# A change to a kernel

A Trainium2 kernel in raw Bass. Each change is traced through the code before it is run; then its result is given, and at the end why.

## The inputs

From the reference program:

~~~python
kernel_name = 'mk_flamingo_gated_d2_seqx_r4_c59b8e'
~~~

The reference program's inputs, by name, type and shape:

~~~text
x: float32 [8, 256, 256]
ctx_1024: float32 [8, 77, 256]
g_xattn: float32 [2]
g_ffn: float32 [2]
L0_ffn_W_r: float32 [256, 256]
L0_ffn_W_k: float32 [256, 256]
L0_ffn_W_v: float32 [256, 256]
L0_ffn_mu_r: float32 [256]
L0_ffn_mu_k: float32 [256]
L1_xattn_w_q: float32 [256, 256]
L1_xattn_b_q: float32 [256]
L1_xattn_w_kv: float32 [256, 512]
L1_xattn_b_kv: float32 [512]
L1_xattn_w_out: float32 [256, 256]
L1_xattn_b_out: float32 [256]
L1_ffn_Wg: float32 [8, 256]
L1_ffn_W1: float32 [8, 1024, 256]
L1_ffn_b1: float32 [8, 1024]
L1_ffn_Wo: float32 [256, 512]
L1_ffn_bo: float32 [256]
~~~

## The kernel

This version passes the check below. Parts that the changes do not touch are left out, as marked.

~~~python
from contextlib import ExitStack
import numpy as np
import concourse.bass as bass
from concourse import mybir
from concourse.alu_op_type import AluOpType as ALU
F32 = mybir.dt.float32
F32R = mybir.dt.float32r
BF16 = mybir.dt.bfloat16
U32 = mybir.dt.uint32
I32 = mybir.dt.int32
ACT = mybir.ActivationFunctionType
AX_X = mybir.AxisListType.X
P = 128
B, T, D = 8, 256, 256
KT = D // P
TT = T // P
C = 77
# ... lines 18 to 24 left out
IT = B // 2
EPS = 1e-5
CAP = B * T + P
TILES = (B * T * TOPK + E * (P - 1)) // P
IDLE = TILES - B * T * TOPK // P
SLOTS = E * CAP + IDLE * P
ROW = D + 16
WAYS = 3
TURNS = TILES // WAYS
assert TILES == WAYS * TURNS
EARLY = 2
assert WAYS * EARLY * P <= B * T * TOPK * (IT - 1) // IT - E * (P - 1)
QT = 4
CXB = 4
# ... lines 39 to 44 stand in the diff
        for one in s if isinstance(s, list) else [s]:
            eng.sem_inc(one, value)
def this(i, w):
    return WAYS * i + w + 1 + WAYS
def before(i, w):
    return WAYS * i + w + 1
def after(eng, sem, count):
    if count > 0:
        eng.wait_ge(sem, count)
def image(n):
    return 0 <= n < B
class Steps:
    def __init__(self, eng, sem, base):
        self.eng, self.sem, self.base, self.n = eng, sem, base, 0
# ... lines 59 to 63 left out
def build(nc, d, out):
    with ExitStack() as ctx:
# ... lines 66 to 73 left out
        w_r, w_k, w_v, w_q, w_out = (sb(n, [P, KT, D]) for n in ("w_r", "w_k", "w_v", "w_q", "w_out"))
        w_kv = sb("w_kv", [P, KT, 2 * D])
# ... lines 76 to 79 left out
        chan = sb("chan", [P, 4, KT])
        rows = sb("rows", [P, 3, D])
        gates = sb("gates", [P, 4])
        tg = sb("tg", [P, 4])
        half_tg = sb("half_tg", [P, 1])
        ident = sb("ident", [P, P])
        tri_ones16 = sb("tri_ones16", [P, 2, P], BF16)
        ident16 = sb("ident16", [P, P], BF16)
        headmask = sb("headmask", [P, 2])
        negsel16 = sb("negsel16", [P, 2 * KT, C], BF16)
        onesel = sb("onesel", [C, 2 * KT, QR])
# ... lines 91 to 96 left out
        table_in = sb("table_in", [P, 1])
# ... lines 98 to 101 left out
        cx = [sb(f"cx{k}", [C, D]) for k in range(CXB)]
        cxT = sb("cxT", [P, B, KT, C])
        aT = pair(sb, "aT", [P, KT, T])
        aTs = pair(sb, "aTs", [P, KT, T + 1])
        kT = pair(sb, "kT", [P, KT, C])
        vbd = pair(sb, "vbd", [C, H, QR])
# ... lines 108 to 114 left out
        ge = [lower[0:C, (2 * KT + u) * T:(2 * KT + u + 1) * T] for u in range(2)]
        gT = [lower[0:C, (2 * KT + 2 + u) * T:(2 * KT + 3 + u) * T] for u in range(2)]
        probs = b_1[0:C, E // 2:E, :].rearrange("p e f -> p (e f)").rearrange("p (c h t) -> p c h t", h=2, t=T)
# ... lines 118 to 122 left out
        half_power = sb("half_power", [P, TT])
# ... lines 124 to 133 left out
        meta = sb("meta", [P, IT, TOPK, 2 * TT, 2])
# ... lines 135 to 161 left out
        kbd = early_sb("kbd", [P, B, KT, 2, C])
        kbd16 = early_sb("kbd16", [P, B, KT, 2, C], BF16)
# ... lines 164 to 177 left out
        kv_spare = flat(w_kv[:, :, :])
        gate_h = [flat(a[:, :, :]) for a in (w_r, w_k, w_v)]
# ... lines 180 to 191 left out
        bank = [ctx.enter_context(nc.psum_tensor(f"bank{i}", [P, 512], F32)) for i in range(8)]
        gen, nums, dens, ring = bank[0:2], bank[2], bank[3], bank[4:8]
        slT_bank = [gen[0][:, 0:D], gen[1][:, 0:D], gen[0][:, D:2 * D]]
        hid = [ring[0:2], ring[2:4], [nums, dens]]
        sum_bank = [gen[0], gen[1], ring[2], ring[3]]
        out_bank = [nums, dens, ring[0], ring[1]]
        slots_dram = nc.dram_tensor("slots_dram", (SLOTS, ROW), F32, kind="Internal").ap()
        hidden_dram = nc.dram_tensor("hidden_dram", (TOPK * B * T + WAYS * P, F), F32, kind="Internal").ap()
        s_first, s_mid, s_small, s_w1, s_b1, s_const, s_tg, s_idle = (sem(n) for n in (
            "s_first", "s_mid", "s_small", "s_w1", "s_b1", "s_const", "s_tg", "s_idle"))
        x_in, cx_in = sems("x_in", B), sems("cx_in", B)
        var_ready, rstd_ready, z_ready, zT_ps, aT_ready = (sem(n) for n in (
            "var_ready", "rstd_ready", "z_ready", "zT_ps", "aT_ready"))
        h_ps, ge_ready, g_ready, k_ps, kT_ready, kbd_ready, o_ps, x1_done = (sem(n) for n in (
            "h_ps", "ge_ready", "g_ready", "k_ps", "kT_ready", "kbd_ready", "o_ps", "x1_done"))
        xk_ready, xr_ready, kk_ps, r_ps, rk_ready, ka_ready, th_ready, y_ps, yb_ready, x2_done = (sem(n) for n in (
            "xk_ready", "xr_ready", "kk_ps", "r_ps", "rk_ready", "ka_ready", "th_ready", "y_ps", "yb_ready", "x2_done"))
        q_ps, q16_ready, q_ready, v_ps, v_ready, s_ps, max_done, mT_ps, mT_ready = (sem(n) for n in (
            "q_ps", "q16_ready", "q_ready", "v_ps", "v_ready", "s_ps", "max_done", "mT_ps", "mT_ready"))
        st_ps, exp_done, den_ps, pv_done, rden_ready, num_ready, spread_ps, attT_ready, out_ps = (sem(n) for n in (
            "st_ps", "exp_done", "den_ps", "pv_done", "rden_ready", "num_ready", "spread_ps", "attT_ready", "out_ps"))
        bout_done, x3_done, var3_ready, rstd3_ready, z3_ready, z3T_ps, aT3_ready, lg_ps, lg_taken = (sem(n) for n in (
            "bout_done", "x3_done", "var3_ready", "rstd3_ready", "z3_ready", "z3T_ps", "aT3_ready", "lg_ps", "lg_taken"))
        dl_ready, el_ready, oh_ready, rank_ps, rank_taken, slot_ready, weights_ready = (sem(n) for n in (
            "dl_ready", "el_ready", "oh_ready", "rank_ps", "rank_taken", "slot_ready", "weights_ready"))
        sent_first, sent, meta_put = (pair(sem, n) for n in ("sent_first", "sent", "meta_put"))
        vec_step, pool_step = sem("vec_step"), sem("pool_step")
# ... lines 219 to 221 left out
        slT_ps, slT_ready, hh_ps, gate_ready, sig_ready, val_ready, gh_ready, number_ready, g_free = (sem(n) for n in (
            "slT_ps", "slT_ready", "hh_ps", "gate_ready", "sig_ready", "val_ready", "gh_ready", "number_ready", "g_free"))
# ... lines 224 to 226 left out
        w_o_hi_ready, w_o_lo_ready = sem("w_o_hi_ready"), sem("w_o_lo_ready")
        y_out_done = pair(sem, "y_out_done")
        s_init, s_clear = sem("s_init"), sem("s_clear")
        block = ctx.enter_context(nc.Block())
        def halves(a):
            return a[:, :].rearrange("p (k t) -> p k t", k=KT)
        def pad(eng, experts):
            eng.wait_ge(s_clear, CLEARED)
            eng.wait_ge(fill_ready, 1)
            for e in experts:
                at = eng.value_load(fill_i[0:1, e:e + 1], min_val=0, max_val=E * CAP - P)
                eng.dma_start(slots_dram[bass.ds(at, P), :], zeros[:, :]).then_inc(pad_done, 16)
        def quadrant(j):
            return slice(QR * j, QR * (j + 1))
# ... lines 241 to 247 stand in the diff
        @block.sync
        def _(sp):
            start(sp, *sl_in, *got_in, value=1)
            start(sp, *y_out_done, value=1)
            def load_x(n):
                sp.dma_start(xres[:, n, :, :], d["x"][n, :, :].rearrange("(t p) d -> p t d", p=P)).then_inc(x_in[n], 16)
            def load_context(n):
                sp.dma_start(cxT[:, n, :, :], d["ctxT"][n, :, :].rearrange("(k p) c -> p k c", p=P)).then_inc(cx_in[n], 16)
                sp.dma_start(cx[n % CXB][:, :], d["ctx"][n, :, :]).then_inc(cx_in[n], 16)
# ... lines 257 to 263 stand in the diff
            for n in range(CXB, B):
                after(sp, o_ps, n - CXB + 1)
                load_context(n)
            for t, n in ((w_q, "w_q"), (rows, "rows"), (ident16, "ident16"), (negsel16, "negsel"), (onesel, "onesel"),
                         (spread, "spread"), (w_out, "w_out"), (w_g, "w_g"), (tri_ones16, "tri_ones"), (iotas, "iotas"),
                         (tile_no, "tile_no"), (numbers, "numbers"), (meta, "meta"), (w_o, "w_o")):
                sp.dma_start(t[:], d[n]).then_inc(s_small, 16)
            for e in range(E):
                sp.dma_start(w_1[:, e, :, :], d["w_1"][e, :, :].rearrange("(k p) f -> p k f", p=P)).then_inc(s_w1, 16)
            sp.wait_ge(xr_ready, B)
            sp.wait_ge(xk_ready, B)
            sp.wait_ge(o_ps, B)
            sp.dma_start(b_1[:, 0:E // 2, :], d["b_1"][:, 0:E // 2, :]).then_inc(s_b1, 16)
            def load_slots(i):
# ... lines 278 to 285 left out
            sent_by(sp, sent_first, IT - 1)
            sent_by(sp, sent, IT - 1)
# ... lines 288 to 294 left out
            sent_by(sp, sent_first, IT)
            sent_by(sp, sent, IT)
# ... lines 297 to 315 left out
            with sp.Fori(0, IT - 2) as i:
# ... lines 317 to 322 left out
            for t in range(TT):
                load_hidden(IT - 1, TT + t)
            for i in range(IT - 2, IT):
                for u in range(2):
                    store(i, u)
            for u in range(2):
                sp.wait_ge(y_out_done[u], 1 + 16 * IT)
        @block.gpsimd
        def _(pool):
            start(pool, number_ready, g_free, value=WAYS)
            start(pool, sum_ready, value=QT)
            pool.memset(half_power[:, :], -0.5).then_inc(s_init, 1)
            for u in range(2):
                pool.memset(aTs[u][:, :, 0:1], 0.0).then_inc(s_init, 1)
            pool.memset(zeros[:, :], 0.0).then_inc(s_clear, 1)
            pool.wait_ge(s_init, 3)
            steps = Steps(pool, pool_step, 0)
            def inverse_deviation(q):
                u = q % 2
                after(pool, var_ready, q + 1)
                after(pool, z_ready, q - 1)
                steps.done(pool.tensor_scalar(shift[u][:, :], mv[u][:, :, 0], -1.0, None, ALU.mult))
                steps.done(pool.tensor_tensor(rstd[u][:, :], mv[u][:, :, 1], half_power[:, :], ALU.pow))
                steps.wait()
                pool.tensor_tensor(shift[u][:, :], shift[u][:, :], rstd[u][:, :], ALU.mult)\
                    .then_inc(rstd_ready, 1)
# ... lines 349 to 355 stand in the diff
                                                 kT[n % 2][:, k, :].unsqueeze(1).to_broadcast([P, 2, C]),
                                                 headmask[:, :].unsqueeze(2).to_broadcast([P, 2, C]), ALU.mult)
                ins.then_inc(kbd_ready, 1)
            def clear():
                for u in range(2):
                    pool.memset(vbd[u][:, :, :], 0.0).then_inc(s_clear, 1)
                    pool.memset(mx16[u][:, :, :], 0.0).then_inc(s_clear, 1)
                    pool.memset(z3own[u][:, :, D:ROW], 0.0).then_inc(s_clear, 1)
                    pool.memset(kaz[u][:, 1, D:ROW], 0.0).then_inc(s_clear, 1)
                pool.memset(ones_row[:, :], 1.0).then_inc(s_clear, 1)
            def idle_rows():
                pool.wait_ge(s_small, 16 * SMALL)
                pool.wait_ge(s_clear, CLEARED - 1)
                pool.tensor_copy(zeros[:, D:D + 1], numbers[:, 0:1]).then_inc(s_clear, 1)
# ... lines 370 to 379 left out
            def inverse_deviation3(n):
# ... lines 381 to 384 left out
                steps.done(pool.tensor_tensor(rstd3[u][:, :], mv3[u][:, :, 1], half_power[:, :], ALU.pow))
# ... lines 386 to 402 left out
                    pool.wait_ge(meta_put[u], TOPK * p + k + 1)
                    pool.tensor_tensor(carrier[:, 3 + u:4 + u], zeros[:, 0:1], zeros[:, 0:1], ALU.add)
                    for t in range(TT):
                        c = k * 2 * TT + TT * u + t
                        pool.indirect_dma_start(
                            out=slots_dram, out_offset=bass.IndirectOffsetOnAxis(ap=slot[p % 2][:, c:c + 1], axis=0),
                            in_=rows_u[:, t, :], in_offset=None).then_inc(counts[u], 16)
            def note(i, w):
                pool.wait_ge(sl_in[w], 1 + 16 * (i + 1))
                pool.wait_ge(gh_ready, before(i, w))
                pool.tensor_tensor(weight[:, w:w + 1], sl[w][:, D + 1:D + 2], zeros[:, 0:1], ALU.add)
                pool.tensor_scalar(number[w], sl[w][:, D:D + 1], numbers[:, 1 + w:2 + w], None,
                                   ALU.min).then_inc(number_ready, 1)
# ... lines 416 to 429 stand in the diff
                    inverse_deviation(2 * B + m + 2)
                if image(m):
                    output_shift(m)
                if image(m - 1):
                    inverse_deviation3(m - 1)
                for p in range(IT):
                    if m == 2 * p + 3:
                        scatter(p, 0)
                    if m == min(2 * p + 4, B + 1):
                        scatter(p, 1)
            for w in range(WAYS):
                note(0, w)
            def send(i, w):
# ... lines 443 to 456 left out
                send(i, 2)
                free(i, 1)
                note(i + 1, 1)
                send(i + 1, 0)
                free(i, 2)
                note(i + 1, 2)
                send(i + 1, 1)
            free(TURNS - 1, 0)
            send(TURNS - 1, 2)
            with pool.Fori(0, IT) as i:
                for q in range(QT):
                    pool.wait_ge(got_in[q], 1 + 16 * (i + 1))
                    pool.wait_ge(sumT_ps, QT * i + q + 1)
# ... lines 470 to 483 stand in the diff
                after(act, zT_ps, q - 1)
                for t in range(TT):
                    ins = act.activation(z[u][:, t, :], xres[:, n, t, :], ACT.Identity, scale=rstd[u][:, t:t + 1],
                                         bias=shift[u][:, t:t + 1])
                ins.then_inc(z_ready, 1)
            def transposed(q):
                u, n, stage = q % 2, q % B, q // B
                after(act, zT_ps, q + 1)
                if stage == 0:
                    after(act, h_ps, n - 1)
                elif stage == 1:
                    after(act, xr_ready, n - 1)
                    after(act, xk_ready, n - 1)
                elif n < 2:
                    after(act, h_ps, B - 1 + n)
                else:
                    after(act, q_ps, n - 1)
                dst = aTs[u][:, :, 1:T + 1] if stage == 1 else aT[u][:, :, :]
                act.activation(dst, halves(nums), ACT.Copy).then_inc(aT_ready, 1)
            def gelu(n):
                after(act, h_ps, n + 1)
                after(act, g_ready, n - 1)
                act.activation(ge[n % 2], ring[n % 2][0:C, 0:T], ACT.Gelu).then_inc(ge_ready, 1)
            def keys(n):
# ... lines 508 to 514 stand in the diff
                u = n % 2
                after(act, kk_ps, n + 1)
                after(act, y_ps, n - 1)
                act.activation(flat(ka[u]), ring[2 + u][:, :], ACT.Relu).then_inc(rk_ready, 1)
                act.wait_ge(rk_ready, n + 1)
                act.activation(flat(ka[u]), flat(ka[u]), ACT.Square).then_inc(ka_ready, 1)
            def receptance(n):
                u = n % 2
                after(act, r_ps, n + 1)
                after(act, x2_done, n - 1)
                act.activation(flat(th[u][:, :, :]), ring[u][:, :], ACT.Tanh, scale=0.5).then_inc(th_ready, 1)
            def queries(n, dst, ready):
                u = n % 2
                after(act, q_ps, n + 1)
# ... lines 529 to 531 left out
                for k in range(KT):
                    ins = act.activation(dst[u][:, k, :], gen[1][:, k * T:(k + 1) * T], ACT.Identity,
                                         bias=chan[:, 2, k:k + 1])
                ins.then_inc(ready, 1)
            def maxima(n):
                after(act, mT_ps, n + 1)
                after(act, st_ps, 8 * (n - 1))
                act.activation(mT[n % 2][:, :], nums[:, 0:T], ACT.Copy).then_inc(mT_ready, 1)
            def exponentials(n, k):
                for j in range(NQ):
# ... lines 542 to 544 left out
                    act.activation(flat(probs[:, NQ * k + j, :, :]), ring[j][0:C, :], ACT.Exp,
                                   scale=HD ** -0.5).then_inc(exp_done, 1)
            def router(p):
                after(act, dl_ready, p + 1)
                after(act, weights_ready, p)
                act.activation(el[:, :, :], dl[:, :, :], ACT.Exp).then_inc(el_ready, 1)
            def normalise3(n):
# ... lines 552 to 555 left out
                for t in range(TT):
                    ins = act.activation(z3[n % 4][:, t, 0:D], xres[:, n, t, :], ACT.Identity,
                                         scale=rstd3[u][:, t:t + 1], bias=shift3[u][:, t:t + 1])
                ins.then_inc(z3_ready, 1)
            def numerators(n):
                after(act, pv_done, KT * (n + 1))
                after(act, attT_ready, n)
                after(act, x2_done, B)
                act.activation(num, halves(nums), ACT.Copy).then_inc(num_ready, 1)
            def transposed3(n):
                after(act, z3T_ps, n + 1)
                after(act, lg_ps, n - 1)
                after(act, r_ps, B)
                act.activation(zc[n % 2][:, :, :], halves(gen[1]), ACT.Copy).then_inc(aT3_ready, 1)
            for s in range(STEPS):
                if s == 0:
                    table(ACT.Gelu)
                if image(s - 2):
# ... lines 574 to 594 stand in the diff
                    queries(m + 1, qT16, q16_ready)
                if image(m):
                    exponentials(m, 1)
                if image(m + 1):
                    queries(m + 1, qT, q_ready)
                if image(m + 2):
                    normalise(2 * B + m + 2)
                for p in range(IT):
                    if m == 2 * p + 3:
                        router(p)
                if image(m - 1):
                    normalise3(m - 1)
                if image(m):
                    numerators(m)
# ... lines 609 to 612 left out
                if image(m + 1):
                    maxima(m + 1)
# ... lines 615 to 622 left out
            def slot_turn(i, more):
                table(ACT.Sigmoid)
# ... lines 625 to 633 left out
            table(ACT.Sigmoid)
# ... lines 635 to 639 left out
                slot_turn(i, True)
            slot_turn(TURNS - 1, False)
            def transposed_sum(i, q):
                act.wait_ge(sumT_ps, QT * i + q + 1 + QT)
                act.wait_ge(out4_ps, QT * i + q + 1)
                act.activation(sumT_hi[q][:, :, :], sum_bank[q][:, :].rearrange("p (a b) -> p a b", a=FT), ACT.Copy)\
                    .then_inc(sumT_ready, 1)
            act.wait_ge(hh_ps, 2 * TILES)
            act.wait_ge(gh_ready, TILES + WAYS)
            act.activation(w_o_hi[:, :, :], w_o[:, :, :], ACT.Copy).then_inc(w_o_hi_ready, 1)
            with act.Fori(0, IT) as i:
                for q in range(QT):
                    transposed_sum(i, q)
        @block.tensor
# ... lines 654 to 660 stand in the diff
                        ins = pe.transpose(dst[:, kt, t * P:(t + 1) * P], src[:, t, kt * P:(kt + 1) * P], ident[:, :])
                return ins
            def by_token(dst, actT, w):
                for t in range(TT):
                    for kt in range(KT):
                        ins = pe.matmul(dst[:, t, :], actT[:, kt, t * P:(t + 1) * P], w[:, kt, :],
                                        start=(kt == 0), stop=(kt == KT - 1))
                return ins
            def by_channel(dst, w, actT):
                for m in range(KT):
                    for kt in range(KT):
                        ins = pe.matmul(dst[:, m, :], w[:, kt, m * P:(m + 1) * P], actT[:, kt, :],
                                        start=(kt == 0), stop=(kt == KT - 1))
                return ins
            def transpose(q):
                after(pe, z_ready, q + 1)
                after(pe, aT_ready, q)
# ... lines 678 to 691 stand in the diff
                    ins = pe.matmul(ring[n % 2][0:C, 0:T], cxT[:, n, kt, :], aT[n % 2][:, kt, :],
                                    start=(kt == 0), stop=(kt == KT - 1))
                ins.then_inc(h_ps, 1)
            def mixed_in(n):
                after(pe, g_ready, n + 1)
                after(pe, x1_done, n - 1)
                dst = halves(ring[2 + n % 2])
                for t in range(TT):
                    ins = pe.matmul(dst[:, t, :], gT[n % 2][:, t * P:(t + 1) * P], cx[n % CXB][:, :], start=True, stop=True)
                ins.then_inc(o_ps, 1)
            def key(n):
                u = n % 2
                after(pe, xk_ready, n + 1)
                after(pe, x1_done, min(B - 1 + n, B))
                after(pe, rk_ready, n - 1)
                by_channel(halves(ring[2 + u]), w_k, xk[u]).then_inc(kk_ps, 1)
            def receptance(n):
                u = n % 2
                after(pe, xr_ready, n + 1)
                after(pe, g_ready, min(B - 1 + n, B))
                after(pe, th_ready, n - 1)
# ... lines 713 to 719 stand in the diff
                by_token(halves(mix_out(n)), ka[n % 2], w_v).then_inc(y_ps, 1)
            def queries(n):
                after(pe, aT_ready, 2 * B + n + 1)
                after(pe, kT_ready, B)
                after(pe, q16_ready, n)
                after(pe, q_ready, n)
                after(pe, aT3_ready, n - 2)
                by_channel(halves(gen[1]), w_q, aT[n % 2]).then_inc(q_ps, 1)
            def context_values(n):
                after(pe, yb_ready, (B - 2, B)[n] if n < 2 else B)
                after(pe, rden_ready, n - 1)
                after(pe, v_ready, n)
                for kt in range(KT):
                    ins = pe.matmul(dens[0:C, D:2 * D], cxT[:, n, kt, :], w_kv[:, kt, D:2 * D],
                                    start=(kt == 0), stop=(kt == KT - 1))
                ins.then_inc(v_ps, 1)
            def scores(n, t):
                u = n % 2
                after(pe, q16_ready, n + 1)
# ... lines 739 to 742 left out
                for k in range(KT):
                    for j in range(NQ):
# ... lines 745 to 748 left out
                        ins = pe.matmul(ring[j][:, k * 2 * C:(k + 1) * 2 * C], qT16[u][quadrant(j), k, t * P:(t + 1) * P],
# ... lines 750 to 752 left out
            def maxima(n):
                after(pe, max_done, 8 * n + 8)
                after(pe, aT_ready, 2 * B + min(n + 2, B))
                after(pe, num_ready, n)
                for t in range(TT):
                    ins = pe.matmul(nums[:, t * P:(t + 1) * P], mx16[n % 2][:, t, :], ident16[:, :], start=True, stop=True)
                ins.then_inc(mT_ps, 1)
            def less_maxima(n, k):
                u = n % 2
                if k == 0:
                    after(pe, q_ready, n + 1)
                    after(pe, mT_ready, n + 1)
                for m in range(2):
                    dst = [ring[j][0:C, m * T:(m + 1) * T] for j in range(NQ)]
# ... lines 767 to 775 left out
            def weigh(n, k):
                u = n % 2
                after(pe, exp_done, 8 * n + NQ * (k + 1))
                if k == 0:
                    after(pe, yb_ready, B)
                    after(pe, v_ready, min(n + 2, B))
                    after(pe, lg_taken, n - 1)
                for m in range(2):
                    for j in range(NQ):
                        ins = pe.matmul(dens[quadrant(j), 0:T], onesel[:, 2 * k + m, :], probs[:, NQ * k + j, m, :],
                                        start=(k == 0 and m == 0), stop=(k == 1 and m == 1))
                if k == 1:
                    ins.then_inc(den_ps, 1)
                for m in range(2):
                    for j in range(NQ):
                        ins = pe.matmul(nums[quadrant(j), k * T:(k + 1) * T], vbd[u][:, HB * k + 2 * j + m, :],
                                        probs[:, NQ * k + j, m, :], start=(m == 0), stop=(m == 1))
                ins.then_inc(pv_done, 1)
# ... lines 794 to 799 stand in the diff
                ins.then_inc(spread_ps, 1)
            def project(n):
                after(pe, attT_ready, n + 1)
                by_token(halves(gen[0]), attT[n % 2], w_out).then_inc(out_ps, 1)
            def transpose3(n):
# ... lines 805 to 811 stand in the diff
                after(pe, aT3_ready, n + 1)
                after(pe, rden_ready, min(n + 2, B))
                after(pe, lg_taken, n)
                for t in range(TT):
                    for kt in range(KT):
                        ins = pe.matmul(dens[:, t * E:(t + 1) * E], zc[n % 2][:, kt, t * P:(t + 1) * P], w_g[:, kt, :],
                                        start=(kt == 0), stop=(kt == KT - 1))
# ... lines 819 to 828 stand in the diff
                        ins = pe.matmul(dst, tri_ones16[:, 1, :], chosen[:, a, :], start=(a == 0), stop=(a == 2 * TT - 1))
                    if t < 2 * TT:
                        ins = pe.matmul(dst, tri_ones16[:, 0, :], chosen[:, t, :], start=(t == 0), stop=True)
                ins.then_inc(rank_ps, 1)
# ... lines 833 to 845 stand in the diff
                    value(r)
                if image(r + 2):
                    transpose(B + r + 2)
                m = s - 2 * B - 2
                if m == -2:
                    pe.wait_ge(s_small, 16 * SMALL)
                if image(m):
                    less_maxima(m, 0)
                if image(m - 1):
# ... lines 855 to 869 stand in the diff
                    transpose3(m - 1)
                if image(m):
                    spread_out(m)
                if image(m - 1):
                    logits(m - 1)
                if image(m + 2):
                    transpose(2 * B + m + 2)
                    context_values(m + 2)
                if image(m + 1):
                    maxima(m + 1)
                if image(m + 2):
                    queries(m + 2)
            pe.wait_ge(early_ready, 1)
            pe.wait_ge(s_w1, 16 * E)
            pe.wait_ge(x3_done, B)
            def take_in(i, w):
                pe.wait_ge(sl_in[w], 1 + 16 * (i + 1))
                pe.wait_ge(slT_ready, before(i, w))
                for kt in range(KT):
                    ins = pe.transpose(slT_bank[w][:, kt * P:(kt + 1) * P], sl[w][:, kt * P:(kt + 1) * P], ident[:, :])
                ins.then_inc(slT_ps, 1)
            def hidden(i, w, between):
# ... lines 892 to 894 left out
                for m in (1, 0):
                    for kt in range(KT):
                        ins = pe.matmul(hid[w][m][:, :], slT[w][:, kt, :],
                                        w_1[:, bass.ds(e, 1), kt, m * F:(m + 1) * F].rearrange("p e f -> p (e f)"),
                                        start=(kt == 0), stop=(kt == KT - 1))
# ... lines 900 to 907 left out
            ranks_of(IT - 1)
            hidden(0, 1, lambda: take_in(0, 2))
            pe.wait_ge(rank_taken, IT)
# ... lines 911 to 917 left out
            def transpose_sum(i, q):
                pe.wait_ge(sum_ready, QT * i + q + 1 + QT)
                pe.wait_ge(sumT_lo_ready, QT * i + q + 1)
                for a in range(FT):
                    ins = pe.transpose(sum_bank[q][:, a * P:(a + 1) * P],
                                       g_sum[q][:, a * P:(a + 1) * P], ident[:, :])
# ... lines 924 to 945 left out
            with pe.Fori(0, IT - 1) as i:
                last_turn(i, True)
            last_turn(IT - 1, False)
        @block.vector
        def _(dve):
# ... lines 951 to 976 left out
            def gate(n):
# ... lines 978 to 980 left out
                dve.tensor_tensor(gT[u], ge[u], ring[u][0:C, 0:T], ALU.mult).then_inc(g_ready, 1)
            def mixed_in(n):
                after(dve, o_ps, n + 1)
                after(dve, z_ready, n + 1)
                dve.scalar_tensor_tensor(residual(n), ring[2 + n % 2][:, :], tg[:, 0:1], residual(n),
                                         ALU.mult, ALU.add).then_inc(x1_done, 1)
            def shift_mix(n):
# ... lines 988 to 993 left out
                for dst, m, ready, read in ((xk, 1, xk_ready, kk_ps), (xr, 0, xr_ready, r_ps)):
                    after(dve, read, n - 1)
                    for k in range(KT):
                        ins = dve.scalar_tensor_tensor(dst[u][:, k, :], diff[u][:, k, :], chan[:, m, k:k + 1],
                                                       prev[:, k, :], ALU.mult, ALU.add)
                    ins.then_inc(ready, 1)
            def received(n):
                u = n % 2
                after(dve, y_ps, n + 1)
                after(dve, th_ready, n + 1)
                dve.scalar_tensor_tensor(flat(th[u][:, :, :]), flat(th[u][:, :, :]), 1.0, mix_out(n)[:, :],
                                         ALU.add, ALU.mult).then_inc(yb_ready, 1)
                after(dve, yb_ready, n + 1)
                after(dve, z_ready, B + n + 1)
                dve.scalar_tensor_tensor(residual(n), flat(th[u][:, :, :]), half_tg[:, 0:1], residual(n),
                                         ALU.mult, ALU.add).then_inc(x2_done, 1)
            def values(n):
# ... lines 1011 to 1015 left out
                from_ps, bias, to = (a.rearrange("p (j c) -> p j c", j=HB) for a in (
                    dens[0:C, D:2 * D], rows[0:C, 0, :], flat(vbd[u][:, :, :])))
# ... lines 1018 to 1021 left out
            def maxima(n, t):
                after(dve, mT_ps, n - 1)
                for j in range(NQ):
                    after(dve, s_ps, 8 * n + NQ * t + j + 1)
                    dve.tensor_reduce(mx16[n % 2][:, t, QR * j:QR * j + 2 * KT],
                                      ring[j][:, 0:2 * KT * C].rearrange("p (h c) -> p h c", h=2 * KT),
                                      AX_X, ALU.max).then_inc(max_done, 1)
            def denominators(n):
# ... lines 1030 to 1032 left out
                dve.reciprocal(rden, dens[:, 0:T]).then_inc(rden_ready, 1)
            def attended(n):
# ... lines 1035 to 1037 left out
                dve.tensor_tensor(attT[n % 2], num, halves(gen[0]), ALU.mult).then_inc(attT_ready, 1)
            def added(n):
                after(dve, out_ps, n + 1)
                after(dve, bout_done, n + 1)
                dve.scalar_tensor_tensor(residual(n), gen[0][:, :], tg[:, 2:3], residual(n),
                                         ALU.mult, ALU.add).then_inc(x3_done, 1)
                after(dve, x3_done, n + 1)
# ... lines 1045 to 1047 left out
            def take_logits(n):
                after(dve, lg_ps, n + 1)
                after(dve, v_ps, min(n + 4, B))
                dve.tensor_copy(flat(lg[:, TT * (n % 2):TT * (n % 2 + 1), :]), dens[:, 0:TT * E]).then_inc(lg_taken, 1)
            def choose(p):
                after(dve, lg_taken, 2 * p + 2)
# ... lines 1054 to 1072 left out
            def place(p):
# ... lines 1074 to 1080 left out
                dve.tensor_tensor(carrier[:, 1:2], carrier[:, 0:1], carrier[:, 0:1], ALU.add).then_inc(rank_taken, 1)
# ... lines 1082 to 1089 left out
            def weights(p):
                after(dve, el_ready, p + 1)
                second = el[:, :, E]
                c.done(dve.tensor_reduce(zsum[:, :], el[:, :, 0:E], AX_X, ALU.add))
                c.done(dve.tensor_scalar(second1[:, :], second, 1.0, None, ALU.add))
                c.wait()
                c.done(dve.scalar_tensor_tensor(zsum[:, :], zsum[:, :], 1e-9, second1[:, :], ALU.mult, ALU.add))
                c.wait()
                c.done(dve.reciprocal(gden[:, :], zsum[:, :]))
                c.wait()
                dve.tensor_scalar(meta[:, p, 0, :, 1], gden[:, :], tg[:, 3:4], None, ALU.mult)
                dve.tensor_tensor(wsum[p % 2][:, :], second1[:, :], gden[:, :], ALU.mult)
                dve.scalar_tensor_tensor(meta[:, p, 1, :, 1], gden[:, :], tg[:, 3:4], second, ALU.mult, ALU.mult)\
                    .then_inc(weights_ready, 1)
# ... lines 1104 to 1120 left out
            def table(c, first, count):
                past_n, pastn_n, no = past[:, 0:count, :], pastn[:, 0:count, :], tile_no[:, 0:count]
                e_n, c_n = tile_e[:, 0:count], tile_c[:, 0:count]
                wide = [1, count, E]
                c.done(dve.tensor_tensor_scan(cum[:, :], ones_row[:, :], ntiles[:, :], 0.0, ALU.mult, ALU.add))
                c.wait()
                c.done(dve.tensor_tensor(past_n, cum[0:1, :].unsqueeze(1).to_broadcast(wide),
                                         no.unsqueeze(2).to_broadcast(wide), ALU.is_le))
                c.wait()
                c.done(dve.tensor_tensor(pastn_n, past_n, step[0:1, :].unsqueeze(1).to_broadcast(wide), ALU.mult))
                c.done(dve.tensor_reduce(e_n, past_n, AX_X, ALU.add))
                c.wait()
                c.done(dve.tensor_reduce(c_n, pastn_n, AX_X, ALU.add))
                c.done(dve.tensor_scalar(tile_w[:, first:first + count], e_n, float(E - 1), None, ALU.min))
                c.wait()
                c.done(dve.scalar_tensor_tensor(c_n, no, used[0:1, 0:1], c_n, ALU.add, ALU.subtract))
                c.done(dve.tensor_scalar(e_n, e_n, float(CAP), None, ALU.mult))
                c.wait()
                c.done(dve.scalar_tensor_tensor(tile_r[:, first:first + count], c_n, float(P), e_n, ALU.mult, ALU.add))
                c.wait()
            def early_table(c, fill):
                c.done(dve.memset(used[:, :], 0.0))
                tiles_filled(c, fill, 0)
                c.done(dve.tensor_copy(step[:, :], ntiles[:, :]))
                c.wait()
                table(c, 0, WAYS * EARLY)
                c.done(dve.tensor_tensor(used[:, 0:E], ntiles[:, :], cum[:, :], ALU.subtract))
                c.wait()
                c.done(dve.tensor_scalar(used[:, 0:E], used[:, 0:E], float(WAYS * EARLY), 0.0, ALU.add, ALU.max))
                c.wait()
                c.done(dve.tensor_tensor(used[:, 0:E], used[:, 0:E], ntiles[:, :], ALU.min))
                c.wait()
                dve.tensor_copy(filled[:, :], ntiles[:, :]).then_inc(early_ready, 1)
            tab = Steps(dve, tab_step, 0)
# ... lines 1155 to 1162 stand in the diff
                    gate(s - 2)
# ... lines 1164 to 1170 stand in the diff
                if image(r + 1):
                    shift_mix(r + 1)
                if r == 3:
                    dve.wait_ge(s_small, 16 * SMALL)
                    dve.tensor_copy(fills[0][:, :], iotas[:, 1, :]).then_inc(s_const, 1)
                    dve.tensor_scalar(rows[:, 1, :], rows[:, 1, :], tg[:, 2:3], None, ALU.mult).then_inc(s_const, 1)
                    dve.tensor_scalar(rows[:, 2, :], rows[:, 2, :], tg[:, 3:4], None, ALU.mult).then_inc(s_const, 1)
                    dve.wait_ge(s_const, 4)
                m = s - 2 * B - 2
                if image(m + 1):
# ... lines 1181 to 1203 stand in the diff
                    if m == 2 * p + 4:
                        output_bias(p)
                if m == B - 1:
                    early_table(tab, fills[(IT - 1) % 2])
            fill = fills[IT % 2]
            dve.tensor_copy(fill_i[:, :], fill[0:1, :]).then_inc(fill_ready, 1)
            tiles_filled(tab, fill, P - 1)
            tab.done(dve.tensor_tensor(ntiles[:, :], ntiles[:, :], used[:, 0:E], ALU.subtract))
            tab.wait()
            tab.done(dve.tensor_tensor(step[:, :], ntiles[:, :], used[:, 0:E], ALU.add))
            tab.wait()
            tab.done(dve.tensor_tensor(step[:, :], step[:, :], used[:, 1:E + 1], ALU.subtract))
            tab.wait()
            table(tab, WAYS * EARLY, TILES - WAYS * EARLY)
            dve.tensor_copy(filled[:, :], ntiles[:, :]).then_inc(tab_ready, 1)
            output_bias(IT - 1)
# ... lines 1220 to 1257 left out
            with dve.Fori(0, IT - 1) as i:
                last_turn(i, True)
            last_turn(IT - 1, False)
def kernel(x, ctx_1024, g_xattn, g_ffn, L0_ffn_W_r, L0_ffn_W_k, L0_ffn_W_v, L0_ffn_mu_r, L0_ffn_mu_k,
# ... lines 1262 to 1278 left out
    negsel = np.ascontiguousarray(np.broadcast_to(negsel[:, :, None], (P, 2 * KT, C)))
    onesel = np.ascontiguousarray(np.broadcast_to(
        (np.arange(QR) % (2 * KT) == np.arange(2 * KT)[:, None]).astype(f32), (C, 2 * KT, QR)))
    spread = ((row[:, None, None] // QR == row // QR)
              & (row[:, None, None] % QR == 2 * np.arange(KT)[:, None] + row % QR // HD)).astype(f32)
    token = (np.arange(IT)[:, None, None] * 2 * TT + np.arange(2 * TT)) * P + row[:, None, None, None]
    meta = np.zeros((P, IT, TOPK, 2 * TT, 2), f32)
    meta[..., 0] = TOPK * token + np.arange(TOPK)[:, None]
    arrays = {
# ... lines 1288 to 1290 left out
        "gates": every(np.stack([np.asarray(g)[l] for l in range(2) for g in (g_xattn, g_ffn)])),
        "w_r": blocks(np.asarray(L0_ffn_W_r).T),
        "w_k": blocks(np.asarray(L0_ffn_W_k).T),
        "w_v": blocks(np.asarray(L0_ffn_W_v).T),
        "w_q": blocks(L1_xattn_w_q),
        "w_kv": blocks(L1_xattn_w_kv),
# ... lines 1297 to 1301 left out
        "chan": np.ascontiguousarray(np.stack(
            [per_channel(a) for a in (L0_ffn_mu_r, L0_ffn_mu_k, L1_xattn_b_q, np.asarray(L1_xattn_b_kv)[:D])], 1)),
        "rows": every(np.stack([np.asarray(L1_xattn_b_kv)[D:], np.asarray(L1_xattn_b_out), np.asarray(L1_ffn_bo)])),
        "ident": np.eye(P, dtype=f32),
        "ident16": np.eye(P, dtype=f32).astype(bf16),
        "tri_ones": np.ascontiguousarray(np.stack([tri, np.ones((P, P), f32)], 1)).astype(bf16),
        "headmask": (row[:, None] % QR // HD == np.arange(2)[None]).astype(f32),
# ... lines 1309 to 1326 left out
~~~

## The check

Each version is built for the chip and then run in the instruction-level simulator with its race detector on. The run must end, and the outputs must be finite and agree with the reference within bounds. A version can fail by a data race, a semaphore race, a deadlock, NaN or inf, wrong values, a read of memory that it has not written, or a refusal by the build. The simulator fills memory that was never written with NaN and refuses most reads of bytes that still belong to an earlier tile. The race detector takes semaphore waits and drains, with what follows from them, as order. Queue order serves between TensorE's matmuls and transposes, except in the row-tile case below; on another engine it does not order a compute instruction's write after an earlier compute instruction's read, whatever the distance. It also counts as data races, when nothing orders them, two engines on one PSUM bank and 32-partition quadrant, reads included; two matmuls from different row tiles of one tiling mode into one bank and quadrant; and two Pool instructions in which different Q7 cores both read or both write the same 16 partitions, the cores being counted from each operand's start partition. A wait on an engine's compute instruction covers its earlier compute instructions. Most reads of SBUF or PSUM bytes last written under another tensor's name are refused, padding included.

## Change 1, to the kernel above

~~~diff
--- before.py
+++ after.py
@@ -39,6 +39,7 @@
 STEPS = 3 * B + 4
 RANKS = 64
 SMALL = 14
+MID = 5
 CLEARED = 11
 def start(eng, *sems, value):
     for s in sems:
@@ -241,7 +242,7 @@
         def mix_out(n):
             return (gen[0], dens)[n % 2]
         def rank_bank(p):
-            return gen[1] if p < IT - 1 else dens
+            return gen[0]
         def sent_by(eng, counts, p):
             for u in range(2):
                 after(eng, counts[u], 16 * TT * p)
@@ -257,7 +258,8 @@
             for n in range(CXB):
                 load_x(n)
                 load_context(n)
-            for t, n in ((headmask, "headmask"), (w_k, "w_k"), (w_r, "w_r"), (w_v, "w_v")):
+            for t, n in ((w_k, "w_k"), (w_r, "w_r"), (w_v, "w_v"), (headmask, "headmask"),
+                         (w_kv, "w_kv")):
                 sp.dma_start(t[:], d[n]).then_inc(s_mid, 16)
             for n in range(CXB, B):
                 load_x(n)
@@ -349,7 +351,7 @@
             def keys(n):
                 after(pool, kT_ready, n + 1)
                 if n == 0:
-                    pool.wait_ge(s_mid, 64)
+                    pool.wait_ge(s_mid, 16 * MID)
                 for k in range(KT):
                     for dst in (kbd16, kbd):
                         ins = pool.tensor_tensor(dst[:, n, k, :, :],
@@ -416,14 +418,14 @@
             for s in range(STEPS):
                 if image(s):
                     inverse_deviation(s)
-                if image(s - 2):
-                    keys(s - 2)
-                if s == B + 2:
-                    clear()
                 r = s - B - 2
                 if image(r + 2):
                     inverse_deviation(B + r + 2)
-                if r == 3:
+                if image(r + 2):
+                    keys(r + 2)
+                if r == 2:
+                    clear()
+                if r == B - 1:
                     idle_rows()
                 m = s - 2 * B - 2
                 if image(m + 2):
@@ -470,14 +472,13 @@
                     pool.tensor_tensor(g_sum[q], got[q][:, 0:F], got[q][:, F:2 * F], ALU.add).then_inc(sum_ready, 1)
         @block.scalar
         def _(act):
-            for t, n in ((gates, "gates"), (ident, "ident"), (chan, "chan"), (w_kv, "w_kv")):
+            for t, n in ((ident, "ident"), (gates, "gates"), (chan, "chan")):
                 act.dma_start(t[:], d[n]).then_inc(s_first, 16)
             start(act, slT_ready, sig_ready, value=WAYS)
             start(act, sumT_ready, value=QT)
-            act.wait_ge(s_first, 64)
-            act.activation(tg[:, :], gates[:, :], ACT.Tanh).then_inc(s_tg, 1)
+            act.wait_ge(s_init, 1)
             def table(function):
-                act.activation(table_in[:, :], gates[:, 0:1], function)
+                act.activation(table_in[:, :], half_power[:, 0:1], function)
             def normalise(q):
                 u, n = q % 2, q % B
                 after(act, rstd_ready, q + 1)
@@ -508,7 +509,7 @@
                 after(act, k_ps, n + 1)
                 after(act, kbd_ready, n - 1)
                 for k in range(KT):
-                    ins = act.activation(kT[n % 2][:, k, :], gen[n % 2][:, k * C:(k + 1) * C], ACT.Identity,
+                    ins = act.activation(kT[n % 2][:, k, :], gen[1][:, k * C:(k + 1) * C], ACT.Identity,
                                          bias=chan[:, 3, k:k + 1])
                 ins.then_inc(kT_ready, 1)
             def key_activation(n):
@@ -574,21 +575,24 @@
                     gelu(s - 2)
                 if image(s - 1):
                     transposed(s - 1)
-                if image(s - 2):
-                    keys(s - 2)
                 if image(s):
                     normalise(s)
+                if s == 0:
+                    act.wait_ge(s_first, 48)
+                    act.activation(tg[:, :], gates[:, :], ACT.Tanh).then_inc(s_tg, 1)
                 r = s - B - 2
-                if r == 0:
-                    table(ACT.Exp)
                 if image(r + 1):
                     transposed(B + r + 1)
+                if image(r + 2):
+                    keys(r + 2)
                 if image(r):
                     key_activation(r)
                     receptance(r)
                 if image(r + 2):
                     normalise(B + r + 2)
                 m = s - 2 * B - 2
+                if m == -1:
+                    table(ACT.Exp)
                 if image(m):
                     exponentials(m, 0)
                 if image(m + 1):
@@ -654,7 +658,7 @@
         def _(pe):
             start(pe, slT_ps, value=WAYS)
             start(pe, sumT_ps, out4_ps, value=QT)
-            pe.wait_ge(s_first, 64)
+            pe.wait_ge(s_first, 48)
             def transposes(dst, src):
                 for kt in range(KT):
                     for t in range(TT):
@@ -678,14 +682,14 @@
                 after(pe, num_ready, q - 2 * B - 1)
                 transposes(halves(nums), z[q % 2]).then_inc(zT_ps, 1)
             def context_keys(n):
-                after(pe, cx_in[n], 32)
-                after(pe, kT_ready, n - 1)
+                after(pe, kT_ready, n)
                 for m in range(KT):
                     for kt in range(KT):
-                        ins = pe.matmul(gen[n % 2][:, m * C:(m + 1) * C], w_kv[:, kt, m * P:(m + 1) * P],
+                        ins = pe.matmul(gen[1][:, m * C:(m + 1) * C], w_kv[:, kt, m * P:(m + 1) * P],
                                         cxT[:, n, kt, :], start=(kt == 0), stop=(kt == KT - 1))
                 ins.then_inc(k_ps, 1)
             def hidden_of(n):
+                after(pe, cx_in[n], 32)
                 after(pe, aT_ready, n + 1)
                 after(pe, g_ready, n - 1)
                 for kt in range(KT):
@@ -713,7 +717,6 @@
                 by_token(halves(ring[u]), xr[u], w_r).then_inc(r_ps, 1)
             def value(n):
                 after(pe, ka_ready, n + 1)
-                after(pe, kT_ready, B)
                 after(pe, yb_ready, n - 1)
                 if n == B - 1:
                     after(pe, v_ready, 1)
@@ -794,6 +797,7 @@
             def spread_out(n):
                 after(pe, rden_ready, n + 1)
                 after(pe, x3_done, n)
+                after(pe, rank_taken, (n - 1) // 2)
                 after(pe, yb_ready, B)
                 for k in range(KT):
                     ins = pe.matmul(gen[0][:, k * T:(k + 1) * T], spread[:, k, :], rden, start=True, stop=True)
@@ -805,7 +809,6 @@
                 after(pe, z3_ready, n + 1)
                 after(pe, q16_ready, min(n + 3, B))
                 after(pe, q_ready, min(n + 3, B))
-                after(pe, rank_taken, n // 2)
                 after(pe, aT3_ready, n)
                 transposes(halves(gen[1]), z3[n % 4]).then_inc(z3T_ps, 1)
             def logits(n):
@@ -819,10 +822,7 @@
                 ins.then_inc(lg_ps, 1)
             def ranks_of(p):
                 after(pe, oh_ready, p + 1)
-                after(pe, q_ready, min(2 * p + 5, B))
-                after(pe, q16_ready, min(2 * p + 5, B))
-                after(pe, aT3_ready, min(2 * p + 2, B))
-                after(pe, lg_taken, min(2 * p + 2, B))
+                after(pe, x3_done, min(2 * p + 3, B))
                 for t in range(2 * TT + 1):
                     dst = rank_bank(p)[:, RANKS + t * E:RANKS + (t + 1) * E]
                     for a in range(t):
@@ -833,13 +833,15 @@
             for s in range(STEPS):
                 if image(s - 1):
                     transpose(s - 1)
-                    context_keys(s - 1)
-                    hidden_of(s - 1)
                 if image(s - 2):
                     mixed_in(s - 2)
+                if image(s - 1):
+                    hidden_of(s - 1)
                 r = s - B - 2
-                if r == 0:
-                    pe.wait_ge(s_mid, 64)
+                if r == -2:
+                    pe.wait_ge(s_mid, 16 * MID)
+                if image(r + 2):
+                    context_keys(r + 2)
                 if image(r):
                     key(r)
                     receptance(r)
@@ -855,15 +857,15 @@
                     project(m - 1)
                 if image(m):
                     less_maxima(m, 1)
-                for p in range(IT - 1):
-                    if m == 2 * p + 3:
-                        ranks_of(p)
                 if image(m):
                     weigh(m, 0)
                 if image(m + 1):
                     scores(m + 1, 0)
                 if image(m):
                     weigh(m, 1)
+                for p in range(IT - 1):
+                    if m == 2 * p + 3:
+                        ranks_of(p)
                 if image(m + 1):
                     scores(m + 1, 1)
                 if image(m - 1):
@@ -1155,8 +1157,8 @@
             for s in range(STEPS):
                 if image(s):
                     moments(s)
-                if s == 0:
-                    dve.wait_ge(s_first, 64)
+                if s == 1:
+                    dve.wait_ge(s_first, 48)
                     dve.wait_ge(s_tg, 1)
                     dve.tensor_scalar(half_tg[:, :], tg[:, 1:2], 0.5, None, ALU.mult).then_inc(s_const, 1)
                 if image(s - 2):
@@ -1164,7 +1166,7 @@
                 if image(s - 3):
                     mixed_in(s - 3)
                 r = s - B - 2
-                if image(r - 1):
+                if image(r - 1) and r < B:
                     received(r - 1)
                 if image(r + 2):
                     moments(B + r + 2)
@@ -1181,23 +1183,27 @@
                     values(m + 1)
                 if image(m + 2):
                     moments(2 * B + m + 2)
+                if m == -1:
+                    received(B - 1)
                 for p in range(IT):
                     if m == 2 * p + 3:
                         choose(p)
                 if image(m - 1):
                     added(m - 1)
+                if image(m + 1):
+                    maxima(m + 1, 0)
                 for p in range(IT):
                     if m == 2 * p + 3:
                         place(p)
-                        weights(p)
-                if image(m + 1):
-                    maxima(m + 1, 0)
                 if image(m):
                     denominators(m)
                 if image(m + 1):
                     maxima(m + 1, 1)
                 if image(m):
                     attended(m)
+                for p in range(IT):
+                    if m == 2 * p + 3:
+                        weights(p)
                 if image(m - 1):
                     take_logits(m - 1)
                 for p in range(IT - 1):
~~~

### Trace

1. The hunks in order.
   - Constants: `MID = 5`.
   - `rank_bank`: always `gen[0]` (was `gen[1]`, and `dens` for the last group).
   - sync: `w_kv` joins the `s_mid` loads (5 x 16 = 80).
   - Pool: `keys` moves to step r+2, `clear` to r == 2, `idle_rows` to r == 7.
   - scalar: three `s_first` loads (48), `table` reads `half_power` behind `s_init`, the tanh moves after `normalise(0)`, `keys` reads `gen[1]` and moves, and the Exp table moves to m == -1.
   - tensor: `context_keys` uses `gen[1]` and moves to r+2, `cx_in` is waited in `hidden_of`, and `value` loses `kT_ready`. `spread_out` gains a `rank_taken` wait, `transpose3` loses one, `ranks_of` gets new waits and moves after `weigh(m, 1)`, and `mixed_in` precedes `hidden_of`.
   - vector: the `s_first` wait moves to s == 1, `received(7)` to m == -1, `place` after `maxima(m + 1, 0)`, and `weights` after `attended`.

2. Start of the scalar engine: is `half_power` written before `table(ACT.Gelu)`? The first Pool increment of `s_init` is on `pool.memset(half_power[:, :], -0.5)`. The later increments come from the same engine, and a completed instruction covers earlier ones, so `act.wait_ge(s_init, 1)` suffices. `gates` and `chan` are read after `act.wait_ge(s_first, 48)`; 3 x 16 = 48. Vector reads `tg` after `s_tg`, and its first use, `mixed_in(0)`, is at s = 3.

3. `half_tg`: written at s = 1 and read by `received(0)` at s = 11, before the `s_const` wait. That read waits `y_ps`, which depends on `ka_ready`, `kk_ps` and a vector `xk_ready` issued after the write. The chain orders it.

4. `w_kv`: the first read is `context_keys(0)` at s = 8 (r = -2), behind `pe.wait_ge(s_mid, 16 * MID)`. Pool reads `headmask` behind the same 80. `cxT[n]` was waited for by `hidden_of(n)`, whose last trip is n = 7 at s = 8, earlier on the tensor queue.

5. `gen[1]` for keys:
   - `context_keys(n)` waits `kT_ready` n, so the scalar read of n-1 is over. n = 0 waits for nothing; 1 waits 1; 7 waits 7.
   - `queries(0)` waits `after(pe, kT_ready, B)`.
   - `value` writes `gen[0]` or `dens`, so the removed `kT_ready` wait guards nothing there.

6. Does the moved keys chain deadlock? At s = 8 scalar `keys(0)` needs `k_ps` 1, issued by tensor just after `hidden_of(7)`. Pool runs `inverse_deviation(8)` before `keys(0)`, so `normalise(8)` is fed. At s = 10, `keys(2)` needs `kbd_ready` 1 from s = 8. At s = 15, `keys(7)` needs 6, from s = 13. No cycle in the printed lines. `kbd` is now written later and its last reads stay in place.

7. `clear` and `idle_rows`: nine increments in `clear` plus one for `zeros` make 10 = CLEARED - 1, then one from `idle_rows`. At s = 17 `idle_rows` needs only `s_small` and those. The waiting lines of the `vbd` and `mx16` users are left out.

8. `received(7)` at s = 17: vector first runs `values(0)`, fed by `context_values(0)` at s = 16, which needs `yb_ready` 6 from `received(5)` at s = 16. Tensor's `value(7)` waits `v_ready` 1, then `y_ps` 8 releases `received(7)`. `context_values(1)` follows on `yb_ready` 8. The chain runs forward.

9. `gen[0]` for ranks, p = 0 at m = 3:
   - `project(2)` writes `gen[0]`, vector `added(2)` reads it and makes `x3_done` 3, and `ranks_of(0)` waits `min(3, 8)` = 3.
   - `spread_out(3)` waits `rank_taken` (3-1)//2 = 1, made by `place(0)`.
   - On vector, `choose(0)`, `added(2)` and `maxima(4, 0)` precede `place(0)`. Tensor gives `scores(4, 0)` and `weigh(3, 1)` before `ranks_of(0)`, so nothing waits backwards.
   - p = 2 at m = 7 is the same: `x3_done` 7 and `rank_taken` 3. `transpose3` writes `gen[1]`, which no longer holds ranks.

10. The last group, p = 3, is outside the step loop: `ranks_of(IT - 1)`, then `hidden(0, 1, lambda: take_in(0, 2))`, then `pe.wait_ge(rank_taken, IT)`. Its waits are `oh_ready` 4 and `x3_done` 8. It now writes `gen[0]` columns from 64 on. Vector's `place(3)`, at m = 9, consumes `rank_bank(3)`; its reading lines are left out, but its carrier write increments `rank_taken`.

11. What shares that bank? `slT_bank = [gen[0][:, 0:D], gen[1][:, 0:D], gen[0][:, D:2 * D]]`, so `take_in(0, 2)` transposes into `gen[0]` columns 256 to 511 on all partitions. Is it held until `place(3)` has read?
    - `take_in(0, 2)` waits `sl_in[2]` 17 and `slT_ready` before(0, 2) = 3, which `start(act, slT_ready, ...)` already gives.
    - The slot loads follow `sent_by(sp, sent_first, IT - 1)` and `sent_by(sp, sent, IT - 1)`, which are about groups 0 to 2 only.
    - The one wait naming `place(3)` is `rank_taken` 4, placed after the call. That spot guarded `dens`, next written through `hid[2] = [nums, dens]`; it is too late for `gen[0]`.

12. Could `hidden(0, 1, ...)` itself hold it? Lines 892 to 894 are left out. Its operands come from `slT[1]`, filled by the scalar engine, and `w_1`; no printed line ties these to `place(3)`. Tensor queue order covers `ranks_of(3)` against `take_in(0, 2)` as writes, not the vector read. The Trainium skill's PSUM page says two engines on one bank and 32-partition quadrant collide even at disjoint columns. The scalar copy of `slT_bank[2]` out of `gen[0]` could meet the vector read likewise.

13. Way 0 in the same bank: `slT_bank[0]` would overlap the rank columns, but its hidden pass needs `slT[0]` in SBUF first. The exact lines (900 to 907) are left out, and this is secondary.

14. Weighing: the early hunks close on named waits, and no hang or missing write was found. The remaining fault is the last rank group in `gen[0]`, with a tensor write to that bank unordered against vector's rank read. The forecast is a PSUM bank data race.

Verdict before the run: it fails with a data race (chance of passing: 9 in 100).

### Result

The version failed with a data race.

~~~text
PsumBankConflict: PSUM bank conflict (core 0): DVE READ(bank0) and the earlier PE WRITE(bank0) both use PSUM bank 0, partitions 0-31, and nothing orders them: the earlier instruction is PE instruction #1140 and engine DVE is only synchronized with PE instructions through #1136.
Prior Instruction I-3631 :  PE Matmult out=[dt.float32@bank0_set+384:[[512, 128], [1, 128]]] in=[dt.float32@ident_set:[[128, 128], [1, 128]], dt.float32@z3own1_set+128:[[544, 128], [1, 128]]] start_tensor_calc=True stop_tensor_calc=True is_transpose=True tile_size=(128, 128) tile_position=(0, 0)  update:S[slT_ps]++1
Current Instruction I-5370 : DVE TensorTensor wait:S[rank_ps]>=4 out=[dt.float32@pos_set:[[32, 128], [1, 32]]] in=[dt.float32@bank0_set+64:[[512, 128], [1, 32]], dt.float32@fill1_set:[[8, 128], [0, 4], [1, 8]]] op=AluOpType.add  update:S[vec_step]++1
~~~

## Trying a fix

Step 11 found this: PE #1140 writes bank0 at +384, the second transpose of `take_in(0, 2)`. DVE, synchronized only through #1136, reads +64 after `rank_ps` 4. `rank_bank` can leave `gen[0]` for the last group; `dens` is already guarded by `rank_taken` IT. Earlier groups stay.

~~~diff
--- before.py
+++ after.py
@@ -243,5 +243,5 @@
             return (gen[0], dens)[n % 2]
         def rank_bank(p):
-            return gen[0]
+            return gen[0] if p < IT - 1 else dens
         def sent_by(eng, counts, p):
             for u in range(2):
@@ -824,4 +824,6 @@
                 after(pe, oh_ready, p + 1)
                 after(pe, x3_done, min(2 * p + 3, B))
+                if p == IT - 1:
+                    after(pe, lg_taken, B)
                 for t in range(2 * TT + 1):
                     dst = rank_bank(p)[:, RANKS + t * E:RANKS + (t + 1) * E]
~~~

The last ranks no longer share a bank with `take_in(0, 2)`, and `rank_taken` IT still precedes the hidden pass into `dens`. `lg_taken` 8 comes from step m = 8 on vector, before `place(3)`, so it frees `dens` without a cycle. Groups 0 to 2 keep `gen[0]`, held by `x3_done` and `rank_taken`. The remaining risk is a later fault in left-out lines that this race hid; the run had already reached the last group. Chance of passing: 88 in 100.

The patched version passed the check.

The pass confirms that `dens` is safe for the last ranks under the simulator's detector; the patched version was not run on a chip. It cures the conflict and gives up `gen[0]` for group 3 alone. For that group it restores the bank and the `lg_taken` 8 wait that the kernel had before the change; that wait was not tested alone. It may repeat what `oh_ready` 4 already gives, since `choose(3)` waits `lg_taken` 8 first, but the printed lines do not show where `oh_ready` is incremented.

## Why change 1 failed

The rule comes from the check and from the Trainium skill's PSUM page: two engines on one bank and 32-partition quadrant need an order, whatever the columns. Before the change the last ranks lay in `dens`, and `pe.wait_ge(rank_taken, IT)` stood ahead of that bank's next use through `hid[2] = [nums, dens]`.

On a chip. A chip would be at risk too: the skill page says such an overlap raises `PSUM_COLLISION` and mostly gives the reader wrong data (not run).

The trace in hindsight. One detail of step 2 is false: the first printed vector read of `tg` is not `mixed_in(0)` at s = 3 but the `half_tg` line at s = 1, which stands right after the `s_tg` wait, so the order still holds. Step 11 decided the case, and step 12 added the quadrant rule. The message settles step 12's doubt about lines 892 to 894: whatever they wait for, the transpose is not ordered with the vector read. Step 10's left-out read in `place(3)` is confirmed. Step 13, and step 12's scalar copy from the same bank, rest on left-out lines, and that copy stays untested; the patched version keeps the last ranks out of that bank. The `vbd` and `mx16` waits that step 7 left open brought no fault in the passing run.

To carry over. When a change moves a PSUM result to another bank, run the last trip outside the loop as well: list the next writers of the new bank and check that each is ordered after the result's reader, by a wait or by what follows from one, since a wait placed for the old bank may come too late.
